# A change to a kernel

A Trainium2 kernel in raw Bass. Each change is traced through the code before it is run; then its result is given, and at the end why.

## The inputs

From the reference program:

~~~python
kernel_name = 'mk_seq_postln_d1_jaxref_r8_c0ec82'
~~~

The reference program's inputs, by name, type and shape:

~~~text
L0_attn_resid: float32 [8, 512, 128]
L0_attn_W_Q: float32 [128, 16, 64]
L0_attn_W_K: float32 [128, 8, 64]
L0_attn_W_V: float32 [128, 8, 64]
L0_attn_W_out: float32 [64, 16, 128]
L0_attn_b_out: float32 [128]
L0_ffn_wqkv: float32 [2, 128, 1536]
L0_ffn_q_scale: float32 [2, 64]
L0_ffn_k_scale: float32 [2, 64]
L0_ffn_wo: float32 [2, 512, 128]
L0_ffn_ln_g: float32 [2, 128]
L0_ffn_ln_b: float32 [2, 128]
L0_ffn_w1: float32 [2, 128, 682]
L0_ffn_b1: float32 [2, 682]
L0_ffn_w2: float32 [2, 341, 128]
L0_ffn_b2: float32 [2, 128]
~~~

## The kernel

This version passes the check below. Parts that the changes do not touch are left out, as marked.

~~~python
from collections import namedtuple
from contextlib import ExitStack
import numpy as np
import concourse.bass as bass
from concourse import mybir
from concourse.alu_op_type import AluOpType as ALU
ACT = mybir.ActivationFunctionType
AX = mybir.AxisListType
F32 = mybir.dt.float32
BF16 = mybir.dt.bfloat16
P = 128
B, S, D = 8, 512, 128
NT = S // P
E = 64
HA, GA = 16, 8
CA = HA // 2
UNITS = CA * NT
PROJECTIONS = CA + GA // 2 + NT
LAYERS, HB = 2, 8
CB = HB // 2
WIN = 64
INNER = HB * E
HID = 341
CH = 3
MCH = [128, 128, HID - 256]
EPS = 1e-5
B2ROW = 96
MASKED = -1e30
CUT = 16
def block_a(sequence, units, depth=2):
    work = []
    def step(engine, name, args, ns, *after):
        work.append((engine, (name, args, sequence), ns, [(e, (n, a, sequence)) for e, n, a in after]))
# ... lines 34 to 36 left out
        earlier = [("dve", ("a_out", (0,), sequence - 1))]
# ... lines 38 to 44 left out
    for n in range(n0, n1):
# ... lines 46 to 59 left out
        step("act", "a_value", u, 160, ("pe", "a_value", u))
    if n1 == UNITS:
        for t in range(NT):
            step("pe", "a_out", (t,), 1750, ("act", "a_value", (UNITS - 1,)))
        step("dve", "a_out", (0,), 2150, ("pe", "a_out", (NT - 1,)))
        step("pool", "a_deviation", (0,), 1250, ("dve", "a_out", (0,)))
# ... lines 66 to 70 left out
    def step(engine, name, args, ns, *after):
        work.append((engine, (name, args, sequence), ns, [(a[0], (a[1], a[2], (sequence, *a[3:])[-1])) for a in after]))
    for l in layers:
        k = (l, 0)
        before = ("dve", "b_w2", (l - 1, 0)) if l else ("dve", "b_w2", (LAYERS - 1, 0), sequence - 1)
# ... lines 76 to 133 left out
ENGINES = ("pe", "act", "dve", "pool", "sp")
def in_order(work, pull, lead, signal):
    ns, after, latest = {}, {}, {}
    for engine, key, t, deps in work:
        step = (engine, key)
        ns[step], after[step] = t, list(deps)
        if (engine, key[0]) in latest:
            after[step].append(latest[engine, key[0]])
        latest[engine, key[0]] = step
    after = {s: [d for d in deps if d in ns] for s, deps in after.items()}
# ... lines 144 to 171 left out
FIRST_WEIGHTS, LOOP_WEIGHTS, LAST_WEIGHTS = (0.05, 100, 250), (0.04, 300, 220), (0.03, 500, 250)
FIRST = in_order(block_a(0, (0, UNITS), 4) + block_a(1, (0, CUT)) + block_b(0, [0]), *FIRST_WEIGHTS)
LOOP = in_order(block_a(0, (CUT, UNITS)) + block_a(1, (0, CUT)) + block_b(-1, [1]) + block_b(0, [0]), *LOOP_WEIGHTS)
LAST = in_order(block_a(0, (CUT, UNITS)) + block_b(-1, [1]) + block_b(0, [0, 1], 2), *LAST_WEIGHTS)
CHAIN_A, CHAIN_B = 2, 4
def program(nc, t_in, out):
    ctx = ExitStack()
    with ctx:
        def sb(name, shape, dt=F32):
            return ctx.enter_context(nc.sbuf_tensor(name, shape, dt))
        def ps(name, shape):
            return ctx.enter_context(nc.psum_tensor(name, shape, F32))
        def sem(name):
            return ctx.enter_context(nc.semaphore(name))
        ident, ident_b = sb("ident", [P, P]), sb("ident_b", [P, P], BF16)
        causal = sb("causal", [P, P], BF16)
        band = sb("band", [P, 2, P], BF16)
# ... lines 189 to 193 left out
        wout, bout = sb("wout", [P, CA, D]), sb("bout", [P, D])
        wqkv, wo = sb("wqkv", [P, LAYERS, 3 * INNER]), sb("wo", [P, LAYERS, CB, D])
        w1, w2 = sb("w1", [P, LAYERS, 2 * HID]), sb("w2", [P, LAYERS, CH, D])
        b1 = sb("b1", [P, LAYERS, 2, CH])
# ... lines 198 to 205 left out
        h_t = sb("h_t", [P, S])
        qk, sq = sb("qk", [P, 2, HB, E]), sb("sq", [P, 2, HB, E])
        r1, r2 = sb("r1", [P, 2, HB, E]), sb("r2", [P, 2, HB, E])
        ssq, ssq_floor, rnorm = sb("ssq", [P, 2, 2 * HB]), sb("ssq_floor", [P, 2, 2 * HB]), sb("rnorm", [P, 2, 2 * HB])
        minus_half = sb("minus_half", [P, 2 * HB])
        qb_t, kb_t = sb("qb_t", [P, CB, P]), sb("kb_t", [P, CB, WIN + S])
        vb, vb_mid = sb("vb", [P, NT, INNER]), sb("vb_mid", [P, NT, INNER])
        b_negmax, b_rowsum, b_rowinv = sb("b_negmax", [P, 2, HB]), sb("b_rowsum", [P, 2, HB]), sb("b_rowinv", [P, 2, HB])
        b_prob, b_prob_t = sb("b_prob", [P, 2, CB, P]), sb("b_prob_t", [P, 2, CB, P])
        o_t = sb("o_t", [P, CB, P])
        x2, x3 = sb("x2", [P, NT, D]), sb("x3", [P, NT, D])
        st_b, mv_b, ve_b, rs_b = sb("st_b", [P, NT, 12]), sb("mv_b", [P, NT, 2]), sb("ve_b", [P, NT]), sb("rs_b", [P, NT])
# ... lines 218 to 221 left out
        b_qk, b_att = ps("b_qk", [P, 2, 512]), ps("b_att", [P, 2, 512])
        early_in, late_in, tables_in = sem("early_in"), sem("late_in"), sem("tables_in")
        consts_ready = sem("consts_ready")
        x_loaded, x_turned, x_t_ready, x_res_ready = sem("x_loaded"), sem("x_turned"), sem("x_t_ready"), sem("x_res_ready")
        projected, proj_act, proj_dve = sem("projected"), sem("proj_act"), sem("proj_dve")
        scored, negmax_ready, exp_done = sem("scored"), sem("negmax_ready"), sem("exp_done")
        rowinv_ready, prob0_ready, prob1_ready, turned = sem("rowinv_ready"), sem("prob0_ready"), sem("prob1_ready"), sem("turned")
        prob_t_act, prob_t_dve, valued, z_ready = sem("prob_t_act"), sem("prob_t_dve"), sem("valued"), sem("z_ready")
        out_done, chain_a, x1_ready = sem("out_done"), sem("chain_a"), sem("x1_ready")
        var_a_ready, eps_a_ready, rs_a_ready = sem("var_a_ready"), sem("eps_a_ready"), sem("rs_a_ready")
        half_ready = sem("half_ready")
        B_SEMS = {}
        def bsem(name, engine):
            s = sem(name)
            B_SEMS.setdefault(engine, []).append(s)
            return s
        h_done, h_ready, h_moved = bsem("h_done", "pe"), bsem("h_ready", "act"), bsem("h_moved", "dve")
        qk_done, v_done, qk_ready, vb_ready = bsem("qk_done", "pe"), bsem("v_done", "pe"), bsem("qk_ready", "act"), bsem("vb_ready", "act")
        sq_ready, r1_ready, r2_ready = bsem("sq_ready", "act"), bsem("r1_ready", "dve"), bsem("r2_ready", "dve")
        ssq_ready, floor_ready, rnorm_ready = bsem("ssq_ready", "dve"), bsem("floor_ready", "pool"), bsem("rnorm_ready", "pool")
        var_b_ready, eps_b_ready, rs_b_ready = bsem("var_b_ready", "dve"), bsem("eps_b_ready", "pool"), bsem("rs_b_ready", "pool")
        rsum_ready, qk_turned = bsem("rsum_ready", "dve"), bsem("qk_turned", "pe")
        rot_q_ready, rot_k_ready = bsem("rot_q_ready", "pool"), bsem("rot_k_ready", "dve")
        qb_ready, kb_ready = bsem("qb_ready", "act"), bsem("kb_ready", "dve")
        b_scored, b_negmax_ready, b_exp_done = bsem("b_scored", "pe"), bsem("b_negmax_ready", "dve"), bsem("b_exp_done", "act")
        b_rowinv_ready, b_turned = bsem("b_rowinv_ready", "dve"), bsem("b_turned", "pe")
# ... lines 248 to 253 left out
        y_out_ready = bsem("y_out_ready", "dve")
        y_stored = sem("y_stored")
        v_hi = [sem(f"v_hi{t}") for t in range(NT)]
        v_lo = [sem(f"v_lo{t}") for t in range(NT)]
        unit_sets = [(a_bank[:, k, :, :], prob[:, k, :, :], prob_t[:, k, :, :]) for k in range(2)]
        unit_sets.append((b_att[:], b_prob[:].rearrange("p s c n -> p s (c n)"), b_prob_t[:].rearrange("p s c n -> p s (c n)")))
        unit_sets.append((b_qk[:], r1[:].rearrange("p s h e -> p s (h e)"), r2[:].rearrange("p s h e -> p s (h e)")))
        def in_flight(b):
            return 4 if type(b) is int and b == 0 else 2
        def unit_set(b, n):
            k = n % in_flight(b)
            return (*unit_sets[k], k)
        def in_heads(ap):
            return ap.rearrange("p s (h e) -> p s h e", h=HB)
        def in_pairs(ap):
            return ap.rearrange("p (c n) -> p c n", c=CB)
        TileSet = namedtuple("TileSet", "qk sq r1 r2 qb_t prob prob_t o_t k")
        tile_sets = [TileSet(qk[:], sq[:], r1[:], r2[:], qb_t[:], b_prob[:], b_prob_t[:], o_t[:], 0),
                     TileSet(in_heads(k_t[:, 0:2, :]), in_heads(k_t[:, 2:4, :]),
                             in_heads(v[:, 0:2, :]), in_heads(v[:, 2:4, :]), in_pairs(q_t[:, 0, :]),
                             prob[:, 0, :, :].rearrange("p s (c n) -> p s c n", c=CB),
                             prob_t[:, 0, :, :].rearrange("p s (c n) -> p s c n", c=CB), in_pairs(q_t[:, 1, :]), 1)]
        def tiles_in_flight(b):
            return 2 if type(b) is int and b == B - 1 else 1
        def tile_set(b, t):
            return tile_sets[t % tiles_in_flight(b)]
        def tile_bank(b, t):
            return (b_att[:], b_qk[:], a_bank[:, 0, :, :], a_bank[:, 1, :, :])[t % (2 * tiles_in_flight(b))]
        def head_bank(i):
            return a_bank[:, i % 4 // 2, i % 2, :]
        def ffn_bank(m):
            return (b_qk if m % 4 >= 2 else b_att)[:, m % 2, :]
        def units_pair(n):
            return n // NT, n % NT, P * (n % NT + 1)
        def walk(order, b, steps):
            for name, args, sequence in order:
                steps[name](b + sequence, *args)
        def all_sequences(eng, engine, steps, between=()):
            order = FIRST[engine]
            k = [name[0] for name, _, _ in order].index("b")
            walk(order[:k], 0, steps)
            for s, value in between:
                eng.wait_ge(s, value)
            walk(order[k:], 0, steps)
            with eng.Fori(1, B - 1) as b:
                walk(LOOP[engine], b, steps)
            walk(LAST[engine], B - 1, steps)
        def need(eng, s, value):
            if not (type(value) is int and value <= 0):
                eng.wait_ge(s, value)
        waited_dve, waited_pool = sem("waited_dve"), sem("waited_pool")
        def wait_apart(eng, passed, s, value):
            eng.wait_ge(s, value)
            eng.sem_inc(passed, 1)
        block = ctx.enter_context(nc.Block())
        @block.sync
        def _(sp):
            for dst, src in ((ident, "ident"), (causal, "causal"), (ident_b, "ident_b"), (wq, "wq"), (wk, "wk"),
                             (wv, "wv"), (wout, "wout")):
                sp.dma_start(dst[:], t_in[src]).then_inc(early_in, 16)
            sp.dma_start(bout[:], t_in["bout"].partition_broadcast(P)).then_inc(early_in, 16)
            sp.sem_inc(y_stored, 16)
            def load(b, _):
                need(sp, x_turned, b)
                need(sp, x_res_ready, b)
                src = t_in["x"][b] if type(b) is int else t_in["x"][bass.ds(b, 1)].rearrange("o s d -> (o s) d")
                sp.dma_start(x_in[:], src.rearrange("(t p) d -> p t d", p=P)).then_inc(x_loaded, 16)
            load(0, 0)
            sp.dma_start(rope[:], t_in["rope"]).then_inc(tables_in, 16)
            sp.dma_start(scale_bc[:], t_in["scales"].partition_broadcast(P)).then_inc(tables_in, 16)
            for dst, src in ((band, "band"), (shift_m, "shift_m"), (last_m, "last_m"), (wqkv, "wqkv"), (wo, "wo"),
                             (w1, "w1"), (w2, "w2"), (b1, "b1"), (ln_gb, "ln_gb")):
                sp.dma_start(dst[:], t_in[src]).then_inc(late_in, 16)
            def v_shift(b, l, t):
                sp.wait_ge(vb_ready, 8 * b + 4 * l + t + 2)
                sp.dma_start(vb_mid[WIN:P, t, :], vb[0:WIN, t, :]).then_inc(v_hi[t], 16)
                if t + 1 < NT:
                    sp.dma_start(vb_mid[0:WIN, t + 1, :], vb[WIN:P, t, :]).then_inc(v_lo[t + 1], 16)
            def store(b, l, _):
                sp.wait_ge(y_out_ready, b + 2)
                if type(b) is int:
                    dst = out[b]
                else:
                    dst = out[bass.ds(b, 1)].rearrange("o s d -> (o s) d")
                sp.dma_start(dst.rearrange("(t p) d -> p t d", p=P), y_out[:]).then_inc(y_stored, 16)
            steps = {"a_load": load, "b_v": v_shift, "b_end": store}
            walk(FIRST["sp"][1:], 0, steps)
            with sp.Fori(1, B - 1) as b:
                walk(LOOP["sp"], b, steps)
            walk(LAST["sp"], B - 1, steps)
            sp.wait_ge(y_stored, 16 * (B + 1))
        @block.tensor
        def _(pe):
            for s in B_SEMS["pe"]:
                pe.sem_inc(s, 1)
            pe.wait_ge(early_in, 16 * 8)
            mm = nc.tensor.matmul
            def turn_x(b, _):
                pe.wait_ge(x_loaded, 16 * (b + 1))
                need(pe, prob_t_dve, UNITS * b)
                need(pe, var_a_ready, b)
                for t in range(NT):
                    last = nc.tensor.transpose(a_bank[:, 1, 1, t * P:(t + 1) * P], x_in[:, t, :], ident[:])
                last.then_inc(x_turned, 1)
            def project(b, i):
                if i == 0:
                    pe.wait_ge(x_t_ready, b + 1)
                    need(pe, z_ready, UNITS * b)
                if i >= 4:
                    pe.wait_ge(proj_dve if i % 2 else proj_act, 8 * b + i // 2 - 1)
                if i < 8:
                    last = mm(head_bank(i), wq[:, i, :], x_t[:], start=True, stop=True)
                elif i < 12:
                    last = mm(head_bank(i), wk[:, i - 8, :], x_t[:], start=True, stop=True)
                else:
                    last = mm(head_bank(i), x_t[:, (i - 12) * P:(i - 11) * P], wv[:], start=True, stop=True)
                last.then_inc(projected, 1)
            def scores(b, n):
                c, i, w = units_pair(n)
                if n == 0:
                    pe.wait_ge(proj_act, 8 * b + 8)
                    pe.wait_ge(proj_dve, 8 * b + 8)
                elif n >= in_flight(b):
                    pe.wait_ge(z_ready, UNITS * b + n + 1 - in_flight(b))
                bank, _, _, _ = unit_set(b, n)
                for h in range(2):
                    half = slice(E * h, E * h + E)
                    mm(bank[:, h, 0:w], q_t[half, c, i * P:(i + 1) * P], k_t[half, c // 2, 0:w],
                       start=True, stop=False)
                for h in range(2):
                    last = mm(bank[:, h, w - P:w], ident_b[:], causal[:], start=False, stop=True)
                last.then_inc(scored, 1)
            def turn(b, n):
                _, i, _ = units_pair(n)
                pe.wait_ge(prob0_ready, UNITS * b + n + 1)
                pe.wait_ge(prob1_ready, UNITS * b + n + 1)
                bank, pr, _, _ = unit_set(b, n)
                for h in range(2):
                    for j in range(i + 1):
                        last = nc.tensor.transpose(bank[:, h, j * P:(j + 1) * P], pr[:, h, j * P:(j + 1) * P], ident[:])
                last.then_inc(turned, 1)
            def value(b, n):
                c, i, _ = units_pair(n)
                pe.wait_ge(prob_t_act, UNITS * b + n + 1)
                pe.wait_ge(prob_t_dve, UNITS * b + n + 1)
                bank, _, pr_t, _ = unit_set(b, n)
                for j in range(i + 1):
                    for h in range(2):
                        g = 2 * (c // 2) + h
                        last = mm(bank[E * h:E * h + E, 0, 0:P], v[:, j, g * E:(g + 1) * E],
                                  pr_t[:, h, j * P:(j + 1) * P], start=(j == 0), stop=(j == i))
                last.then_inc(valued, 1)
            def out_a(b, t):
                if t == 0:
                    pe.wait_ge(z_ready, UNITS * b + UNITS)
                for c in range(CA):
                    last = mm(a_bank[:, 0, 0, t * P:(t + 1) * P], z_t[:, c, t * P:(t + 1) * P], wout[:, c, :],
                              start=(c == 0), stop=(c == CA - 1))
                if t == NT - 1:
                    last.then_inc(out_done, 1)
            def shift(b, l, _):
                src = x1 if l == 0 else x3
                if l == 0:
                    pe.wait_ge(x1_ready, b + 1)
                pe.wait_ge(x3_ready, 2 * b + l + 1)
                for t in range(NT):
                    last = nc.tensor.transpose(b_att[:, 1, t * P:(t + 1) * P], src[:, t, :], ident[:])
                last.then_inc(h_done, 1)
            def qkv(b, l, t):
                bank = tile_bank(b, t)
                T = 8 * b + 4 * l + t
                if t == 0:
                    pe.wait_ge(h_ready, 2 * b + l + 2)
                    pe.wait_ge(h_moved, 2 * b + l + 2)
                    pe.wait_ge(u_ready, CH * (2 * b + l) + 1)
                elif t >= 2 * tiles_in_flight(b):
                    pe.wait_ge(o_ready, T)
                    pe.wait_ge(x2_ready, T)
                lhs = h_t[:, t * P:(t + 1) * P]
                mm(bank[:, 0, :], lhs, wqkv[:, l, 0:INNER], start=True, stop=True)
                mm(bank[:, 1, :], lhs, wqkv[:, l, INNER:2 * INNER], start=True, stop=True).then_inc(qk_done, 1)
            def value_in(b, l, t):
                bank = tile_bank(b, t)
                pe.wait_ge(qk_ready, 8 * b + 4 * l + t + 2)
                mm(bank[:, 0, :], h_t[:, t * P:(t + 1) * P], wqkv[:, l, 2 * INNER:], start=True, stop=True).then_inc(v_done, 1)
            def turn_qk(b, l, t):
                u = tile_set(b, t)
                bank = tile_bank(b, t)
                T = 8 * b + 4 * l + t
                pe.wait_ge(rot_q_ready, T + 2)
                pe.wait_ge(rot_k_ready, T + 2)
                pe.wait_ge(vb_ready, T + 2)
                for s in range(2):
                    for c in range(CB):
                        last = nc.tensor.transpose(bank[:, s, c * P:(c + 1) * P],
                                                   u.sq[:, s, 2 * c:2 * c + 2, :].rearrange("p h e -> p (h e)"), ident[:])
                last.then_inc(qk_turned, 1)
            def b_score(b, l, t):
                u = tile_set(b, t)
                bank = tile_bank(b, t)
                T = 8 * b + 4 * l + t
                pe.wait_ge(qb_ready, T + 2)
                pe.wait_ge(kb_ready, T + 2)
                for s in range(2):
                    mm(bank[:, s, :], ident_b[:],
                       band[:, min(t, 1), :].unsqueeze(1).broadcast_to([P, CB, P]), start=True, stop=True)
                for c in range(CB):
                    for w in range(2):
                        for s in range(2):
                            half = slice(E * s, E * s + E)
                            k0 = t * P + WIN * w
                            last = mm(bank[WIN * w:WIN * w + WIN, s, c * P:(c + 1) * P],
                                      u.qb_t[half, c, WIN * w:WIN * w + WIN], kb_t[half, c, k0:k0 + P],
                                      start=False, stop=True, skip_group_check=True)
                last.then_inc(b_scored, 1)
            def b_turn(b, l, t, s):
                u = tile_set(b, t)
                bank = tile_bank(b, t)
                pe.wait_ge(b_prob1_ready if s else b_prob0_ready, 8 * b + 4 * l + t + 2)
                for c in range(CB):
                    last = nc.tensor.transpose(bank[:, s, c * P:(c + 1) * P], u.prob[:, s, c, :], ident[:])
                last.then_inc(b_turned, 1)
            def b_value(b, l, t):
                u = tile_set(b, t)
                bank = tile_bank(b, t)
                T = 8 * b + 4 * l + t
                pe.wait_ge(b_pt_act, T + 2)
                pe.wait_ge(b_pt_dve, T + 2)
                pe.wait_ge(v_hi[t], 16 * (2 * b + l) + 16)
                if t:
                    pe.wait_ge(v_lo[t], 16 * (2 * b + l) + 16)
                pe.wait_ge(vb_ready, T + 2)
                for c in range(CB):
                    for w in range(2):
                        for s in range(2):
                            h = 2 * c + s
                            src = vb if w else vb_mid
                            last = mm(bank[E * s:E * s + E, 0, c * P + WIN * w:c * P + WIN * w + WIN],
                                      src[:, t, h * E:(h + 1) * E], u.prob_t[:, s, c, WIN * w:WIN * w + WIN],
                                      start=True, stop=True)
                last.then_inc(b_valued, 1)
            def b_wo(b, l, t):
                u = tile_set(b, t)
                bank = tile_bank(b, t)
                pe.wait_ge(o_ready, 8 * b + 4 * l + t + 2)
                for c in range(CB):
                    last = mm(bank[:, 1, 0:D], u.o_t[:, c, :], wo[:, l, c, :], start=(c == 0), stop=(c == CB - 1))
                last.then_inc(wo_done, 1)
            def norm(b, l, _):
                pe.wait_ge(x2_ready, 8 * b + 4 * l + 5)
                mm(b_qk[:, 0, 0:NT * E], shift_m[:], x2[:, :, E:P], start=True, stop=True)
                last = mm(b_qk[:, 0, E:NT * E], last_m[:], x2[:, 0:NT - 1, E:P], start=False, stop=True,
                          skip_group_check=True)
                last.then_inc(shifted, 1)
            def turn_f(b, l, _):
                pe.wait_ge(x_hat_ready, 2 * b + l + 2)
                for t in range(NT):
                    last = nc.tensor.transpose(b_qk[:, 1, t * P:(t + 1) * P], x_hat[:, t, :], ident[:])
                last.then_inc(f_turned, 1)
            def ffn(b, l, m):
                L = 2 * b + l
                ch, part = m % CH, 1 - m // CH
                if m == 0:
                    pe.wait_ge(f_ready, L + 2)
                if m > 3:
                    pe.wait_ge(gelu_done, CH * L + m - 2)
                o = part * HID + ch * P
                mm(ffn_bank(m)[0:MCH[ch], :], w1[:, l, o:o + MCH[ch]], f_t[:], start=True, stop=True).then_inc(w1_done, 1)
            def w2_mul(b, l, _):
                L = 2 * b + l
                pe.wait_ge(u_ready, CH * L + CH + 1)
                for t in range(NT):
                    for ch in range(CH):
                        last = mm(b_att[:, 0, t * P:(t + 1) * P], u_t[:, ch, t * P:(t + 1) * P], w2[:, l, ch, :],
                                  start=(ch == 0), stop=(ch == CH - 1))
                last.then_inc(w2_done, 1)
# ... lines 530 to 535 left out
        def _(act):
# ... lines 537 to 539 left out
            def turn_x(b, _):
                act.wait_ge(x_turned, b + 1)
                nc.scalar.copy(x_t[:], a_bank[:, 1, 1, :]).then_inc(x_t_ready, 1)
            def project(b, i):
                act.wait_ge(projected, 16 * b + i + 1)
                if i < 8:
                    last = nc.scalar.mul(q_t[:, i, :], head_bank(i), E ** -0.5)
                elif i < 12:
                    last = nc.scalar.copy(k_t[:, i - 8, :], head_bank(i))
                else:
                    last = nc.scalar.copy(v[:, i - 12, :], head_bank(i))
                last.then_inc(proj_act, 1)
            def exponentials(b, n):
                _, _, w = units_pair(n)
                N = UNITS * b + n
                need(act, turned, N + 1 - in_flight(b))
                bank, pr, _, k = unit_set(b, n)
                for h in range(2):
                    act.wait_ge(negmax_ready, 2 * N + h + 1)
                    af(pr[:, h, 0:w], bank[:, h, 0:w], ACT.Exp, bias=negmax[:, k, h:h + 1], accum_out=rowsum[:, k, h:h + 1]).then_inc(exp_done, 1)
            def turn(b, n):
                _, _, w = units_pair(n)
                N = UNITS * b + n
                act.wait_ge(turned, N + 1)
                need(act, valued, N + 1 - in_flight(b))
                bank, _, pr_t, _ = unit_set(b, n)
                nc.scalar.copy(pr_t[:, 0, 0:w], bank[:, 0, 0:w]).then_inc(prob_t_act, 1)
            def value(b, n):
                c, i, _ = units_pair(n)
                act.wait_ge(valued, UNITS * b + n + 1)
                need(act, out_done, b)
                bank, _, _, _ = unit_set(b, n)
                nc.scalar.copy(z_t[:, c, i * P:(i + 1) * P], bank[:, 0, 0:P]).then_inc(z_ready, 1)
            def shift(b, l, _):
                act.wait_ge(h_done, 2 * b + l + 2)
                nc.scalar.copy(h_t[0:E, :], b_att[0:E, 1, :]).then_inc(h_ready, 1)
            def qkv(b, l, t):
                u = tile_set(b, t)
                bank = tile_bank(b, t)
                T = 8 * b + 4 * l + t
                act.wait_ge(qk_done, T + 2)
                act.wait_ge(r2_ready, T + 2 - tiles_in_flight(b))
                act.wait_ge(sq_ready, T + 2 - tiles_in_flight(b))
                nc.scalar.copy(u.qk[:].rearrange("p s h e -> p s (h e)"), bank[:]).then_inc(qk_ready, 1)
            def squares(b, l, t):
                u = tile_set(b, t)
                T = 8 * b + 4 * l + t
                act.wait_ge(qk_ready, T + 2)
                act.wait_ge(qk_turned, T + 2 - tiles_in_flight(b))
                act.wait_ge(ssq_ready, T + 2 - tiles_in_flight(b))
                af(u.sq[:], u.qk[:], ACT.Square).then_inc(sq_ready, 1)
            def value_out(b, l, t):
                bank = tile_bank(b, t)
                act.wait_ge(v_done, 8 * b + 4 * l + t + 2)
                nc.scalar.copy(vb[:, t, :], bank[:, 0, :]).then_inc(vb_ready, 1)
            def turn_qk(b, l, t):
                u = tile_set(b, t)
                bank = tile_bank(b, t)
                act.wait_ge(qk_turned, 8 * b + 4 * l + t + 2)
                act.wait_ge(b_scored, 8 * b + 4 * l + t + 2 - tiles_in_flight(b))
                nc.scalar.copy(u.qb_t[:].rearrange("p c n -> p (c n)"), bank[:, 0, :]).then_inc(qb_ready, 1)
            def b_exp(b, l, t, s):
                u = tile_set(b, t)
                bank = tile_bank(b, t)
                T = 8 * b + 4 * l + t
                act.wait_ge(b_negmax_ready, 2 * T + s + 2)
                before = 2 * (T - tiles_in_flight(b)) + s + 2
                need(act, b_turned, before)
                need(act, b_rowinv_ready, before)
                for c in range(CB):
                    k = s * CB + c
                    last = af(u.prob[:, s, c, :], bank[:, s, c * P:(c + 1) * P], ACT.Exp,
                              bias=b_negmax[:, u.k, k:k + 1], accum_out=b_rowsum[:, u.k, k:k + 1])
                last.then_inc(b_exp_done, 1)
            def b_turn(b, l, t, _):
                u = tile_set(b, t)
                bank = tile_bank(b, t)
                T = 8 * b + 4 * l + t
                act.wait_ge(b_turned, 2 * T + 2)
                act.wait_ge(b_valued, T + 2 - tiles_in_flight(b))
                nc.scalar.copy(u.prob_t[:, 0, :, :].rearrange("p c n -> p (c n)"), bank[:, 0, :]).then_inc(b_pt_act, 1)
            def b_value(b, l, t):
                u = tile_set(b, t)
                bank = tile_bank(b, t)
                act.wait_ge(b_valued, 8 * b + 4 * l + t + 2)
                act.wait_ge(wo_done, 8 * b + 4 * l + t + 2 - tiles_in_flight(b))
                nc.scalar.copy(u.o_t[:].rearrange("p c n -> p (c n)"), bank[:, 0, :]).then_inc(o_ready, 1)
            def turn_f(b, l, _):
                act.wait_ge(f_turned, 2 * b + l + 2)
                af(f_t[:], b_qk[:, 1, :], ACT.Identity, scale=ln_gb[:, l, 0:1], bias=ln_gb[:, l, 1:2]).then_inc(f_ready, 1)
            def gelus(b, l, _):
                L = 2 * b + l
                act.wait_ge(u_ready, CH * L + 1)
                for ch in range(CH):
                    k = MCH[ch]
                    act.wait_ge(w1_done, 6 * L + ch + 2)
                    af(gelu[0:k, ch, :], ffn_bank(ch)[0:k, :], ACT.Gelu, bias=b1[0:k, l, 1, ch:ch + 1]).then_inc(gelu_done, 1)
            steps = {"a_turn_x": turn_x, "a_project": project, "a_scores": exponentials, "a_turn": turn,
                     "a_value": value, "b_shift": shift, "b_qk": qkv, "b_squares": squares, "b_v": value_out, "b_turn_qk": turn_qk, "b_exp": b_exp,
                     "b_turn_p": b_turn, "b_value": b_value, "b_turn_f": turn_f, "b_gelu": gelus}
            all_sequences(act, "act", steps, [(late_in, 16 * 9)])
        @block.vector
        def _(dve):
            vec = nc.vector
            for s in B_SEMS["dve"]:
                dve.sem_inc(s, 1)
            vec.memset(kb_t[:, :, 0:WIN], 0.0)
            vec.memset(h_t[E:P, 0:1], 0.0)
            vec.memset(vb_mid[0:WIN, 0, :], 0.0)
            vec.memset(u_t[E:P, CH - 1, :], 0.0).then_inc(chain_a, 1)
            dve.wait_ge(chain_a, 1)
# ... lines 651 to 661 left out
            def link(b, k, ins):
                ins.then_inc(chain_a, 1)
                wait_apart(dve, waited_dve, chain_a, b * CHAIN_A + k + 2)
            def link_b(b, k, ins):
                ins.then_inc(chain_b, 1)
                wait_apart(dve, waited_dve, chain_b, b * CHAIN_B + k + 2)
            def project(b, i):
                dve.wait_ge(projected, 16 * b + i + 1)
                if i < 8:
                    last = vec.tensor_scalar(q_t[:, i, :], head_bank(i), E ** -0.5, None, ALU.mult)
                elif i < 12:
                    last = vec.tensor_copy(k_t[:, i - 8, :], head_bank(i))
                else:
                    last = vec.tensor_copy(v[:, i - 12, :], head_bank(i))
                last.then_inc(proj_dve, 1)
            def scores(b, n):
                _, _, w = units_pair(n)
                N = UNITS * b + n
                dve.wait_ge(scored, N + 1)
                bank, _, _, k = unit_set(b, n)
                for h in range(2):
                    vec.tensor_reduce(negmax[:, k, h:h + 1], bank[:, h, 0:w], AX.X, ALU.max,
                                      negate=True).then_inc(negmax_ready, 1)
            def inverse(b, n):
                _, _, w = units_pair(n)
                N = UNITS * b + n
                _, pr, _, k = unit_set(b, n)
                for h in range(2):
                    dve.wait_ge(exp_done, 2 * N + h + 1)
                    vec.reciprocal(rowinv[:, k, h:h + 1], rowsum[:, k, h:h + 1]).then_inc(rowinv_ready, 1)
                wait_apart(dve, waited_dve, rowinv_ready, 2 * N + 2)
                vec.tensor_scalar(pr[:, 1, 0:w], pr[:, 1, 0:w], rowinv[:, k, 1:2], 1.0,
                                  ALU.mult, ALU.mult).then_inc(prob1_ready, 1)
            def turn(b, n):
                _, _, w = units_pair(n)
                N = UNITS * b + n
                dve.wait_ge(turned, N + 1)
                need(dve, valued, N + 1 - in_flight(b))
                bank, _, pr_t, _ = unit_set(b, n)
                vec.tensor_copy(pr_t[:, 1, 0:w], bank[:, 1, 0:w]).then_inc(prob_t_dve, 1)
            def out_a(b, _):
                dve.wait_ge(out_done, b + 1)
                dve.wait_ge(x_res_ready, b + 1)
                link(b, 0, vec.tensor_tensor(y[:].rearrange("p t d -> p (t d)"), a_bank[:, 0, 0, :],
                                          x_res[:].rearrange("p t d -> p (t d)"), ALU.add))
                for t in range(NT):
                    last = vec.bn_stats(st_a[:, t, :], y[:, t, :])
                link(b, 1, last)
                for t in range(NT):
                    last = vec.bn_aggr(mv_a[:, t, :], st_a[:, t, :])
                last.then_inc(var_a_ready, 1)
            def norm_a(b, _):
                dve.wait_ge(rs_a_ready, b + 1)
                for t in range(NT):
                    last = vec.tensor_scalar(x1[:, t, :], y[:, t, :], mv_a[:, t, 0:1], rs_a[:, t:t + 1],
                                             ALU.subtract, ALU.mult)
                last.then_inc(x1_ready, 1)
            def shift(b, l, _):
                dve.wait_ge(h_done, 2 * b + l + 2)
                vec.tensor_copy(h_t[E:P, 1:S], b_att[E:P, 1, 0:S - 1]).then_inc(h_moved, 1)
            def cosines(b, l, t):
                u = tile_set(b, t)
                T = 8 * b + 4 * l + t
                dve.wait_ge(qk_ready, T + 2)
                dve.wait_ge(rot_q_ready, T + 2 - tiles_in_flight(b))
                dve.wait_ge(rot_k_ready, T + 2 - tiles_in_flight(b))
                for s in range(2):
                    cos = table[:, l, 0, t, s, :].unsqueeze(1).broadcast_to([P, HB, E])
                    last = vec.tensor_tensor(u.r1[:, s, :, :], u.qk[:, s, :, :], cos, ALU.mult)
                last.then_inc(r1_ready, 1)
            def sines(b, l, t):
                u = tile_set(b, t)
                T = 8 * b + 4 * l + t
                dve.wait_ge(qk_ready, T + 2)
                dve.wait_ge(rsum_ready, T + 2 - tiles_in_flight(b))
                for s in range(2):
                    sin = table[:, l, 1, t, s, :].rearrange("p (h e) -> p h e", h=2).unsqueeze(1)
                    swapped = u.qk[:, s, :, :].rearrange("p n (h e) -> p n h e", h=2)[:, :, ::-1, :]
                    last = vec.tensor_tensor(u.r2[:, s, :, :].rearrange("p n (h e) -> p n h e", h=2), swapped,
                                             sin.broadcast_to([P, HB, 2, E // 2]), ALU.mult)
                last.then_inc(r2_ready, 1)
            def rotated(b, l, t):
                u = tile_set(b, t)
                T = 8 * b + 4 * l + t
                dve.wait_ge(r1_ready, T + 2)
                dve.wait_ge(r2_ready, T + 2)
                vec.tensor_tensor(u.r1[:], u.r1[:], u.r2[:], ALU.add).then_inc(rsum_ready, 1)
            def unit_k(b, l, t):
                u = tile_set(b, t)
                T = 8 * b + 4 * l + t
                dve.wait_ge(rsum_ready, T + 2)
                dve.wait_ge(rnorm_ready, T + 2)
                dve.wait_ge(qk_turned, T + 2 - tiles_in_flight(b))
                vec.tensor_tensor(u.sq[:, 1, :, :], u.r1[:, 1, :, :], rnorm[:, u.k, HB:].unsqueeze(2).broadcast_to([P, HB, E]),
                                  ALU.mult).then_inc(rot_k_ready, 1)
            def square_sums(b, l, t):
                u = tile_set(b, t)
                T = 8 * b + 4 * l + t
                dve.wait_ge(sq_ready, T + 2)
                dve.wait_ge(floor_ready, T + 2 - tiles_in_flight(b))
                vec.tensor_reduce(ssq[:, u.k, :], u.sq[:].rearrange("p s h e -> p (s h) e"), AX.X, ALU.add).then_inc(ssq_ready, 1)
            def turn_qk(b, l, t):
                bank = tile_bank(b, t)
                dve.wait_ge(qk_turned, 8 * b + 4 * l + t + 2)
                vec.tensor_copy(kb_t[:, :, WIN + t * P:WIN + (t + 1) * P],
                                bank[:, 1, :].rearrange("p (c n) -> p c n", c=CB)).then_inc(kb_ready, 1)
            def b_max(b, l, t, s):
                u = tile_set(b, t)
                bank = tile_bank(b, t)
                T = 8 * b + 4 * l + t
                dve.wait_ge(b_scored, T + 2)
                need(dve, b_exp_done, 2 * (T - tiles_in_flight(b)) + s + 2)
                vec.tensor_reduce(b_negmax[:, u.k, s * CB:(s + 1) * CB], bank[:, s, :].rearrange("p (c n) -> p c n", c=CB),
                                  AX.X, ALU.max, negate=True).then_inc(b_negmax_ready, 1)
            def b_inverse(b, l, t, s):
                u = tile_set(b, t)
                k = 2 * (8 * b + 4 * l + t) + s + 2
                dve.wait_ge(b_exp_done, k)
                if s == 0:
                    dve.wait_ge(b_prob0_ready, 8 * b + 4 * l + t + 2 - tiles_in_flight(b))
                pairs = slice(s * CB, (s + 1) * CB)
                vec.reciprocal(b_rowinv[:, u.k, pairs], b_rowsum[:, u.k, pairs]).then_inc(b_rowinv_ready, 1)
                if s:
                    dve.wait_ge(b_rowinv_ready, k)
                    vec.tensor_tensor(u.prob[:, 1, :, :], u.prob[:, 1, :, :], b_rowinv[:, u.k, pairs].unsqueeze(2).broadcast_to([P, CB, P]),
                                      ALU.mult).then_inc(b_prob1_ready, 1)
            def b_turn(b, l, t, _):
                u = tile_set(b, t)
                bank = tile_bank(b, t)
                T = 8 * b + 4 * l + t
                dve.wait_ge(b_turned, 2 * T + 3)
                dve.wait_ge(b_valued, T + 2 - tiles_in_flight(b))
                vec.tensor_copy(u.prob_t[:, 1, :, :].rearrange("p c n -> p (c n)"), bank[:, 1, :]).then_inc(b_pt_dve, 1)
            def b_wo(b, l, t):
                bank = tile_bank(b, t)
                dve.wait_ge(wo_done, 8 * b + 4 * l + t + 2)
                vec.tensor_tensor(x2[:, t, :], bank[:, 1, 0:D], (x1 if l == 0 else x3)[:, t, :], ALU.add).then_inc(x2_ready, 1)
            def stats(b, l, _):
                L = 2 * b + l
                dve.wait_ge(x2_ready, 4 * L + 5)
                dve.wait_ge(shifted, L + 2)
                for t in range(NT):
                    vec.bn_stats(st_b[:, t, 0:6], x2[:, t, 0:E])
                    last = vec.bn_stats(st_b[:, t, 6:12], b_qk[:, 0, t * E:(t + 1) * E])
                link_b(b, l, last)
                for t in range(NT):
                    last = vec.bn_aggr(mv_b[:, t, :], st_b[:, t, :])
                last.then_inc(var_b_ready, 1)
            def norm(b, l, _):
                dve.wait_ge(rs_b_ready, 3 * b + l + 2)
                for t in range(NT):
                    for src, o in ((x2[:, t, 0:E], 0), (b_qk[:, 0, t * E:(t + 1) * E], E)):
                        last = vec.tensor_scalar(x_hat[:, t, o:o + E], src, mv_b[:, t, 0:1], rs_b[:, t:t + 1],
                                                 ALU.subtract, ALU.mult)
                last.then_inc(x_hat_ready, 1)
            def ffn(b, l, m):
                L, ch = 2 * b + l, m - CH
                k = MCH[ch]
                dve.wait_ge(w1_done, 6 * L + m + 2)
                dve.wait_ge(gelu_done, CH * L + ch + 2)
                vec.scalar_tensor_tensor(out=u_t[0:k, ch, :], in0=ffn_bank(m)[0:k, :], scalar=b1[0:k, l, 0, ch:ch + 1],
                                         in1=gelu[0:k, ch, :], op0=ALU.add, op1=ALU.mult).then_inc(u_ready, 1)
            def w2_add(b, l, _):
                L = 2 * b + l
                dve.wait_ge(w2_done, L + 2)
                vec.tensor_tensor(x3[:].rearrange("p t d -> p (t d)"), b_att[:, 0, :],
                                  x2[:].rearrange("p t d -> p (t d)"), ALU.add).then_inc(x3_ready, 1)
            def end_stats(b, l, _):
                dve.wait_ge(x3_ready, 2 * b + 3)
                dve.wait_ge(y_stored, 16 * b + 16)
                link_b(b, 2, vec.tensor_tensor(x2[:], x3[:], x1[:], ALU.add))
                for t in range(NT):
                    last = vec.bn_stats(st_b[:, t, 0:6], x2[:, t, :])
                link_b(b, 3, last)
                for t in range(NT):
                    last = vec.bn_aggr(mv_b[:, t, :], st_b[:, t, 0:6])
                last.then_inc(var_b_ready, 1)
            def end(b, l, _):
                dve.wait_ge(rs_b_ready, 3 * b + 2 + 2)
                for t in range(NT):
                    last = vec.tensor_scalar(y_out[:, t, :], x2[:, t, :], mv_b[:, t, 0:1], rs_b[:, t:t + 1],
                                             ALU.subtract, ALU.mult)
                last.then_inc(y_out_ready, 1)
# ... lines 845 to 850 left out
        def _(pool):
# ... lines 852 to 856 left out
            def turn_x(b, _):
                pool.wait_ge(x_loaded, 16 * (b + 1))
                need(pool, var_a_ready, b)
                nc.gpsimd.tensor_tensor(x_res[:], x_in[:], bout[:].unsqueeze(1).broadcast_to([P, NT, D]),
                                        ALU.add).then_inc(x_res_ready, 1)
            def scaled(b, n):
                _, _, w = units_pair(n)
                wait_apart(pool, waited_pool, rowinv_ready, 2 * (UNITS * b + n) + 1)
                _, pr, _, k = unit_set(b, n)
                nc.gpsimd.tensor_scalar(pr[:, 0, 0:w], pr[:, 0, 0:w], rowinv[:, k, 0:1], 1.0,
                                        ALU.mult, ALU.mult).then_inc(prob0_ready, 1)
            def lengths(b, l, t):
                u = tile_set(b, t)
                T = 8 * b + 4 * l + t
                wait_apart(pool, waited_pool, ssq_ready, T + 2)
                nc.gpsimd.tensor_scalar(ssq_floor[:, u.k, :], ssq[:, u.k, :], 1e-24, None, ALU.max).then_inc(floor_ready, 1)
                pool.wait_ge(floor_ready, T + 2)
                pool.wait_ge(rot_q_ready, T + 2 - tiles_in_flight(b))
                pool.wait_ge(rot_k_ready, T + 2 - tiles_in_flight(b))
                nc.gpsimd.tensor_tensor(rnorm[:, u.k, :], ssq_floor[:, u.k, :], minus_half[:], ALU.pow).then_inc(rnorm_ready, 1)
            def unit(b, l, t):
                u = tile_set(b, t)
                T = 8 * b + 4 * l + t
                pool.wait_ge(rsum_ready, T + 2)
                pool.wait_ge(rnorm_ready, T + 2)
                pool.wait_ge(qk_turned, T + 2 - tiles_in_flight(b))
                nc.gpsimd.tensor_tensor(u.sq[:, 0, :, :], u.r1[:, 0, :, :], rnorm[:, u.k, 0:HB].unsqueeze(2).broadcast_to([P, HB, E]),
                                        ALU.mult).then_inc(rot_q_ready, 1)
            def b_inverse(b, l, t, _):
                u = tile_set(b, t)
                pool.wait_ge(b_rowinv_ready, 2 * (8 * b + 4 * l + t) + 2)
                nc.gpsimd.tensor_tensor(u.prob[:, 0, :, :], u.prob[:, 0, :, :], b_rowinv[:, u.k, 0:CB].unsqueeze(2).broadcast_to([P, CB, P]),
                                        ALU.mult).then_inc(b_prob0_ready, 1)
            def out_a(b, _):
                wait_apart(pool, waited_pool, var_a_ready, b + 1)
                nc.gpsimd.tensor_scalar(ve_a[:], mv_a[:, :, 1], EPS, None, ALU.add).then_inc(eps_a_ready, 1)
                pool.wait_ge(eps_a_ready, b + 1)
                nc.gpsimd.tensor_tensor(rs_a[:], ve_a[:], minus_half[:, 0:NT], ALU.pow).then_inc(rs_a_ready, 1)
            def inverse_deviation(b, k, _):
                wait_apart(pool, waited_pool, var_b_ready, 3 * b + k + 2)
                nc.gpsimd.tensor_scalar(ve_b[:], mv_b[:, :, 1], EPS, None, ALU.add).then_inc(eps_b_ready, 1)
                pool.wait_ge(eps_b_ready, 3 * b + k + 2)
                nc.gpsimd.tensor_tensor(rs_b[:], ve_b[:], minus_half[:, 0:NT], ALU.pow).then_inc(rs_b_ready, 1)
            all_sequences(pool, "pool", {"a_deviation": out_a, "b_deviation": inverse_deviation, "a_turn_x": turn_x, "a_inverse": scaled,
                                         "b_lengths": lengths, "b_unit": unit, "b_inverse": b_inverse})
def constants():
# ... lines 903 to 905 left out
    causal = np.where(k > q, MASKED, 0.0)
    qw = (i % WIN)[:, None]
    seen = (k >= qw) & (k <= qw + WIN)
    first = seen & ((k >= WIN) | (q >= WIN))
    band = np.stack([np.where(first, 0.0, MASKED), np.where(seen, 0.0, MASKED)], 1)
    half = np.arange(0, E, 2, dtype=np.float32)
# ... lines 912 to 914 left out
    base = (half + np.float32(0.4 * E)) / np.float32(1.4 * E)
    power = (t - S // 2) / np.float32(WIN // 2)
    scale = (base[None, :] ** power[:, None]).astype(np.float32)
    cos, sin = np.cos(freqs), np.sin(freqs)
# ... lines 919 to 923 left out
    last = np.zeros((P, P))
    last[P - 1, 0] = 1.0
    return {
        "ident": np.eye(P, dtype=np.float32), "ident_b": np.eye(P).astype(bf), "causal": causal.astype(bf),
        "band": band.astype(bf), "shift_m": np.eye(P, k=1, dtype=np.float32), "last_m": last.astype(np.float32),
        "rope": np.ascontiguousarray(rope),
    }
def kernel(**inputs):
# ... lines 932 to 946 left out
    arrays["wqkv"] = c(a["L0_ffn_wqkv"].transpose(1, 0, 2))
    arrays["wo"] = c(a["L0_ffn_wo"].reshape(LAYERS, CB, P, D).transpose(2, 0, 1, 3))
    arrays["w1"] = c(a["L0_ffn_w1"].transpose(1, 0, 2))
    w2 = _np.zeros((LAYERS, CH * P, D), _np.float32)
# ... lines 951 to 959 left out
    for name, arr in arrays.items():
        feed[f"in_{name}"] = arr
        t_in[name] = nc.dram_tensor(f"in_{name}", arr.shape, _mybir.dt.from_np(arr.dtype), kind="ExternalInput").ap()
    out = nc.dram_tensor("out_0", (B, S, D), F32, kind="ExternalOutput").ap()
# ... lines 964 to 967 left out
~~~

## The check

Each version is built for the chip and then run in the instruction-level simulator with its race detector on. The run must end, and the outputs must be finite and agree with the reference within bounds. A version can fail by a data race, a semaphore race, a deadlock, NaN or inf, wrong values, a read of memory that it has not written, or a refusal by the build. The simulator fills memory that was never written with NaN and refuses most reads of bytes that still belong to an earlier tile.

## Change 1, to the kernel above

~~~diff
--- before.py
+++ after.py
@@ -301,7 +301,7 @@
         def need(eng, s, value):
             if not (type(value) is int and value <= 0):
                 eng.wait_ge(s, value)
-        waited_dve, waited_pool = sem("waited_dve"), sem("waited_pool")
+        waited_dve, waited_pool, waited_pe = sem("waited_dve"), sem("waited_pool"), sem("waited_pe")
         def wait_apart(eng, passed, s, value):
             eng.wait_ge(s, value)
             eng.sem_inc(passed, 1)
@@ -386,11 +386,14 @@
             def turn(b, n):
                 _, i, _ = units_pair(n)
                 pe.wait_ge(prob0_ready, UNITS * b + n + 1)
-                pe.wait_ge(prob1_ready, UNITS * b + n + 1)
+                wait_apart(pe, waited_pe, prob1_ready, UNITS * b + n + 1)
                 bank, pr, _, _ = unit_set(b, n)
                 for h in range(2):
                     for j in range(i + 1):
-                        last = nc.tensor.transpose(bank[:, h, j * P:(j + 1) * P], pr[:, h, j * P:(j + 1) * P], ident[:])
+                        for r in range(2):
+                            rows = slice(E * r, E * r + E)
+                            o = (h * (i + 1) + j) * E
+                            last = nc.tensor.transpose(bank[:, r, o:o + E], pr[rows, h, j * P:(j + 1) * P], ident[rows, rows])
                 last.then_inc(turned, 1)
             def value(b, n):
                 c, i, _ = units_pair(n)
@@ -400,8 +403,9 @@
                 for j in range(i + 1):
                     for h in range(2):
                         g = 2 * (c // 2) + h
+                        o = (h * (i + 1) + j) * E
                         last = mm(bank[E * h:E * h + E, 0, 0:P], v[:, j, g * E:(g + 1) * E],
-                                  pr_t[:, h, j * P:(j + 1) * P], start=(j == 0), stop=(j == i))
+                                  pr_t[:, :, o:o + E], start=(j == 0), stop=(j == i))
                 last.then_inc(valued, 1)
             def out_a(b, t):
                 if t == 0:
@@ -442,11 +446,14 @@
                 T = 8 * b + 4 * l + t
                 pe.wait_ge(rot_q_ready, T + 2)
                 pe.wait_ge(rot_k_ready, T + 2)
-                pe.wait_ge(vb_ready, T + 2)
+                wait_apart(pe, waited_pe, vb_ready, T + 2)
                 for s in range(2):
                     for c in range(CB):
-                        last = nc.tensor.transpose(bank[:, s, c * P:(c + 1) * P],
-                                                   u.sq[:, s, 2 * c:2 * c + 2, :].rearrange("p h e -> p (h e)"), ident[:])
+                        for r in range(2):
+                            rows = slice(E * r, E * r + E)
+                            o = (s * CB + c) * E
+                            last = nc.tensor.transpose(bank[:, r, o:o + E],
+                                                       u.sq[rows, s, 2 * c:2 * c + 2, :].rearrange("p h e -> p (h e)"), ident[rows, rows])
                 last.then_inc(qk_turned, 1)
             def b_score(b, l, t):
                 u = tile_set(b, t)
@@ -597,7 +604,8 @@
                 bank = tile_bank(b, t)
                 act.wait_ge(qk_turned, 8 * b + 4 * l + t + 2)
                 act.wait_ge(b_scored, 8 * b + 4 * l + t + 2 - tiles_in_flight(b))
-                nc.scalar.copy(u.qb_t[:].rearrange("p c n -> p (c n)"), bank[:, 0, :]).then_inc(qb_ready, 1)
+                nc.scalar.copy(u.qb_t[:].rearrange("p c (r n) -> p r c n", r=2),
+                               bank[:, :, 0:CB * E].rearrange("p r (c n) -> p r c n", c=CB)).then_inc(qb_ready, 1)
             def b_exp(b, l, t, s):
                 u = tile_set(b, t)
                 bank = tile_bank(b, t)
@@ -763,8 +771,8 @@
             def turn_qk(b, l, t):
                 bank = tile_bank(b, t)
                 dve.wait_ge(qk_turned, 8 * b + 4 * l + t + 2)
-                vec.tensor_copy(kb_t[:, :, WIN + t * P:WIN + (t + 1) * P],
-                                bank[:, 1, :].rearrange("p (c n) -> p c n", c=CB)).then_inc(kb_ready, 1)
+                vec.tensor_copy(kb_t[:, :, WIN + t * P:WIN + (t + 1) * P].rearrange("p c (r n) -> p r c n", r=2),
+                                bank[:, :, CB * E:].rearrange("p r (c n) -> p r c n", c=CB)).then_inc(kb_ready, 1)
             def b_max(b, l, t, s):
                 u = tile_set(b, t)
                 bank = tile_bank(b, t)
~~~

### Trace

1. Hunks in order.
   - `waited_pe` is a new semaphore beside `waited_dve`, `waited_pool`.
   - PE `turn` (block A): the wait on `prob1_ready` goes through `wait_apart`. Each 128-row transpose becomes two 64-row ones, with output `bank[:, r, o:o + E]` and `o = (h * (i + 1) + j) * E`.
   - PE `value`: the moving operand becomes `pr_t[:, :, o:o + E]`.
   - PE `turn_qk` (block B): the wait on `vb_ready` goes through `wait_apart`. The transposes are halved the same way, with `o = (s * CB + c) * E`, into banks r = 0, 1.
   - ACT `turn_qk`: reads `bank[:, :, 0:CB * E]` into `u.qb_t`.
   - DVE `turn_qk`: reads `bank[:, :, CB * E:]` into `kb_t`.

2. `waited_pe`. `wait_apart` does `eng.wait_ge(s, value)` then `eng.sem_inc(passed, 1)`. The compared semaphores and values are the same as before: `UNITS * b + n + 1` and `T + 2`. No printed line waits on `waited_pe`, so its increments can satisfy no wait by mistake. `pe.sem_inc` is already issued on this engine for `B_SEMS["pe"]`. One more semaphore is small against the 256 on the core, of which some are reserved; the total cannot be formed, because lines are left out.

3. Are the halved transposes legal? `pr[rows, h, j*P:(j+1)*P]` is 64 partitions by 128 columns, starting at partition 0 or 64. `ident[rows, rows]` is a 64×64 diagonal block, hence an identity, on the same partitions. Then in.T @ identity is [128, 64], which matches `bank[:, r, o:o + E]`. Start partitions 0 and 64 are allowed row positions. All are fp32, so no 2-byte packing applies.

4. Do two row tiles meet in one bank? The Trainium skill says that different row tiles must not write one PSUM bank at once. Here r = 0 always goes to bank 0 of the set and r = 1 to bank 1. Each bank receives only one row tile from this loop, so that question ends at the index `r` in `bank[:, r, ...]`.

5. Column ranges for `turn`. With i = 0, w = 128: (h, j) = (0,0), (1,0) give o = 0, 64, so columns 0 to 127 are filled in each bank. With i = 1, w = 256: o = 0, 64, 128, 192, ending at 256. With i = 3, w = 512: the last o is (4+3)*64 = 448, ending at 512, one full 2 KiB bank. The copies `pr_t[:, 0, 0:w]` on ACT and `pr_t[:, 1, 0:w]` on DVE therefore cover exactly the written columns.

6. Values in `value`. `pr_t[:, :, o:o + E]` is [128, 2, 64]: r outer, 64 queries inner, so the order is query r*64 + n, the original order of 128. Output `bank[E*h:E*h+E, 0, 0:P]` is 64 by 128. A moving operand with two free dims against a flat output already appears in `b_score`, with the band broadcast [P, CB, P]. The two heads use different quadrants of bank 0, as before. Values are right.

7. Ordering of `turn` against its neighbours. Both banks are overwritten only after `prob0_ready` and `prob1_ready`, which follow both exponentials through `rowinv_ready` and `exp_done`. ACT then reads bank 0 and DVE reads bank 1, apart. `value` waits for `prob_t_act` and `prob_t_dve` before it writes bank 0. Reuse of `pr_t` is held on both engines by `need(..., valued, N + 1 - in_flight(b))`. Block A is clean.

8. `turn_qk` on PE. For s = 0, c = 0..3: o = 0, 64, 128, 192, which is q in columns 0 to 255. For s = 1: o = 256 to 448, which is k in 256 to 511. Each of bank 0 and bank 1 now holds half of q and half of k. Before it, `qk_ready` (inside `value_in`) and `vb_ready` free both banks. The prior contents are consumed.

9. Copy shapes. `u.qb_t[:]` as "p c (r n) -> p r c n" is [128, 2, 4, 64]. `bank[:, :, 0:256]` as "p r (c n)" is the same. `kb_t` is viewed over its 128 columns in the same way. Reads start at 4-byte elements, in PSUM, on engines that may read it. Each element lands at query r*64 + n of pair c, so values are right here too.

10. Who reads which bank now? ACT:
   `act.wait_ge(qk_turned, 8 * b + 4 * l + t + 2)`, then `act.wait_ge(b_scored, ... + 2 - tiles_in_flight(b))`, then a read of `bank[:, :, 0:CB * E]`.
   DVE:
   `dve.wait_ge(qk_turned, 8 * b + 4 * l + t + 2)`, then a read of `bank[:, :, CB * E:]`.
   Before the change ACT read `bank[:, 0, :]` and DVE `bank[:, 1, :]`. Now both read banks 0 and 1, all 128 partitions, in disjoint columns.

11. Does anything order the two? First tile, b = 0, l = 0, t = 0: both wait for `qk_turned` >= 2. ACT also asks `b_scored` >= 1, which the initial increment meets. DVE does not wait on `qb_ready`; ACT does not wait on `kb_ready`. Tile t = 1 in the one-in-flight case: `qk_turned` >= 3 on both; `b_scored` >= 2 on ACT belongs to tile 0, which PE issued earlier. The last sequence, with two in flight, uses `a_bank` or `b_qk` as `tile_bank`, with the same pair of waits. `b_score` joins them afterwards, by waiting for both `qb_ready` and `kb_ready`.

12. Is a read against a read harmless? The Trainium skill says not: two engines on one bank and quadrant at once collide, ScalarE read with VectorE read included and at disjoint columns, and the readers get wrong data. The rest of the kernel keeps clear of this: `shift` splits `b_att` bank 1 between ACT on partitions 0 to 63 and DVE on 64 to 127, `turn` and `b_turn` split by bank, and `project` alternates banks. The exact engine order inside `in_order` is left out, but it gives only per-engine order, so it adds no edge between ACT and DVE.

13. Could the overlap be missed in time? Both engines are released by the same increment of `qk_turned`, and each read covers 512 elements per partition over two banks in the same r-outer order. Other queued work may shift one of them, but over 64 tiles nothing forbids an overlap.

14. Weighing. Shapes, values, row tiles and block A hold. The one fault found is in the `turn_qk` copies: ACT and DVE read the same two PSUM banks and quadrants with no edge between them. It is possible on every tile and is met at the first tile of block B. The remaining doubt is whether the detector counts two reads. The forecast is a PSUM bank conflict reported as a race.

Verdict before the run: it fails with a data race (chance of passing: 25 in 100).

### Result

The version failed with a data race.

~~~text
PsumBankConflict: PSUM bank conflict (core 0): Activation READ(b_att) and the earlier DVE READ(b_att) both use PSUM bank 6, partitions 0-31, and nothing orders them: the earlier instruction is DVE instruction #256 and engine Activation is only synchronized with DVE instructions through #252.
Prior Instruction I-8037 : DVE TensorCopy wait:S[qk_turned]>=2 out=[dt.float32@kb_t_set+64:[[2304, 128], [64, 2], [576, 4], [1, 64]]] in=[dt.float32@b_att_set+256:[[1024, 128], [512, 2], [1, 256]]]  update:S[kb_ready]++1
Current Instruction I-5518 : ACT TensorCopy wait:S[b_scored]>=1 out=[dt.float32@qb_t_set:[[512, 128], [64, 2], [128, 4], [1, 64]]] in=[dt.float32@b_att_set:[[1024, 128], [512, 2], [1, 256]]]  update:S[qb_ready]++1
~~~

## Trying a fix

Steps 10 to 12 found this: at T = 0 the ACT copy into `qb_t` and DVE #256 into `kb_t` both read `b_att`, meeting in bank 6, partitions 0-31; ACT knows DVE only through #252. Splitting the copies by bank separates the engines without ordering their copies.

~~~diff
--- before.py
+++ after.py
@@ -605,6 +605,7 @@
                 act.wait_ge(qk_turned, 8 * b + 4 * l + t + 2)
                 act.wait_ge(b_scored, 8 * b + 4 * l + t + 2 - tiles_in_flight(b))
-                nc.scalar.copy(u.qb_t[:].rearrange("p c (r n) -> p r c n", r=2),
-                               bank[:, :, 0:CB * E].rearrange("p r (c n) -> p r c n", c=CB)).then_inc(qb_ready, 1)
+                nc.scalar.copy(u.qb_t[:, :, 0:E], bank[:, 0, 0:CB * E].rearrange("p (c n) -> p c n", c=CB))
+                nc.scalar.copy(kb_t[:, :, WIN + t * P:WIN + t * P + E],
+                               bank[:, 0, CB * E:].rearrange("p (c n) -> p c n", c=CB)).then_inc(qb_ready, 1)
             def b_exp(b, l, t, s):
                 u = tile_set(b, t)
@@ -771,7 +772,10 @@
             def turn_qk(b, l, t):
                 bank = tile_bank(b, t)
+                u = tile_set(b, t)
                 dve.wait_ge(qk_turned, 8 * b + 4 * l + t + 2)
-                vec.tensor_copy(kb_t[:, :, WIN + t * P:WIN + (t + 1) * P].rearrange("p c (r n) -> p r c n", r=2),
-                                bank[:, :, CB * E:].rearrange("p r (c n) -> p r c n", c=CB)).then_inc(kb_ready, 1)
+                dve.wait_ge(b_scored, 8 * b + 4 * l + t + 2 - tiles_in_flight(b))
+                vec.tensor_copy(u.qb_t[:, :, E:P], bank[:, 1, 0:CB * E].rearrange("p (c n) -> p c n", c=CB))
+                vec.tensor_copy(kb_t[:, :, WIN + t * P + E:WIN + (t + 1) * P],
+                                bank[:, 1, CB * E:].rearrange("p (c n) -> p c n", c=CB)).then_inc(kb_ready, 1)
             def b_max(b, l, t, s):
                 u = tile_set(b, t)
~~~

ACT now reads only bank index 0 and DVE only index 1, each filling one 64-query half of both operands. `b_score` waits for both counts, so every half is present. DVE now also writes `qb_t`, so the added `b_scored` wait guards its reuse. That wait names an earlier tile, but the engine orders are partly left out; a circular wait is the main risk, likely small. A second fault in block A could also appear. Chance of passing: 83 in 100.

The patched version passed the check.

The pass confirms that separating the two engines by bank removes the reported conflict; the patched version was not run on a chip. It cures the fault and keeps every halved transpose. It gives up two single copies for four and holds DVE's copies until an earlier tile's `b_scored`. `qb_t`, now written by DVE too, needs that order, but no run tested the wait alone. A wait of DVE on `qb_ready` before its copy could order the two reads instead; it was not tried.

## Why change 1 failed

The deciding rule is that two engines must not use one PSUM bank and quadrant at once, reads and disjoint columns included. The Trainium skill's PSUM page states it and the check enforces it. Before the change ACT read bank 0 and DVE bank 1, so the same waits were enough. On a chip, overlapping reads would be harmed: the page measures an error and wrong data for ScalarE-read with VectorE-read.

The trace in hindsight. Steps 10 to 12 decided it.

Step 11 is false in one place: the last sequence "uses `a_bank` or `b_qk`" leaves out t = 0, where `tile_bank` gives `b_att`. The finding is unaffected.

The result settles step 14's doubt: the detector does count two reads. Step 7's clean finding for block A agrees with the patched version, which passed with those halved transposes in place.

Step 12 drew "it adds no edge between ACT and DVE" from the left-out body of `in_order`, which the printed code cannot show: one engine's order can complete a path through other waits. The message, which finds this pair unordered, bears the conclusion out.

To carry over. When a change re-lays a PSUM result so that two engines' copies split it by columns instead of by bank, check that the bank or the quadrant still differs, or that waits order the copies, even if both only read.
